# A change to a kernel

A Trainium2 kernel in Tile for eight cores. Each change is traced through the code before it is run; then its result is given, and at the end why.

## The inputs

From the reference program:

~~~python
kernel_name = 'mk_sandwich_d1_jaxref_r8_11794c'
~~~

The reference program's inputs, by name, type and shape, before any split over the cores:

~~~text
L0_attn_x: bfloat16 [8, 1024, 128]
L0_attn_Wq: bfloat16 [128, 128]
L0_attn_Wk: bfloat16 [128, 128]
L0_attn_Wv: bfloat16 [128, 128]
L0_attn_Wo: bfloat16 [128, 128]
L0_attn_bo: bfloat16 [128]
L0_attn_ln_g: bfloat16 [128]
L0_attn_ln_b: bfloat16 [128]
L0_attn_q_gamma: bfloat16 [64]
L0_attn_k_gamma: bfloat16 [64]
L0_ffn_W_up: bfloat16 [64, 1024]
L0_ffn_A_up: bfloat16 [64, 64, 32]
L0_ffn_B_up: bfloat16 [64, 64, 32]
L0_ffn_scale_up: bfloat16 [1]
L0_ffn_bias_up: bfloat16 [4096]
L0_ffn_W_down: bfloat16 [64, 4096]
L0_ffn_A_down: bfloat16 [64, 32, 64]
L0_ffn_B_down: bfloat16 [64, 32, 64]
L0_ffn_scale_down: bfloat16 [1]
L0_ffn_bias_down: bfloat16 [1024]
~~~

## The kernel

This version passes the check below. Lines that stand in the diff are not repeated here, as marked.

~~~python
import math
from concourse import mybir
F = mybir.dt.float32
R = mybir.dt.float32r
H = mybir.dt.float16
B = mybir.dt.bfloat16
I32 = mybir.dt.int32
U32 = mybir.dt.uint32
AF = mybir.ActivationFunctionType
ALU = mybir.AluOpType
AX = mybir.AxisListType
ENG = mybir.EngineType
def input_shard_spec():
    return {"L0_attn_x": (("core_a", "core_b", "hbm"), None, None)}
def col(ap):
    return ap.rearrange("(p o) -> p o", o=1)
def row(ap):
    return ap.rearrange("(o p) -> o p", o=1)
def flat(ap):
    n = len(ap.shape) - 1
    names = " ".join("abcdef"[:n])
    return ap.rearrange("p %s -> p (%s)" % (names, names)) if n > 1 else ap
def kernel(tc, ins, outs):
    nc = tc.nc
    I = {k.replace("L0_attn_", "").replace("L0_ffn_", "f_"): v for k, v in ins.items()}
# ... lines 26 to 37 stand in the diff
    def S(name, shape, dt):
        return sb.tile(shape, dt, name=name, tag=TAGS.get(name, name))
    def PS():
        return psp.tile([128, 1024], F, name="pa", tag="pa")
    def ROT(name, shape, dt):
        return rot.tile(shape, dt, name=name, tag="p")
    x = S("x", [128, 8, 128], B)
    SP.dma_start(out=x[:], in_=I["x"][0].rearrange("(t r) c -> t r c", r=8))
    wqkv = S("wqkv", [128, 3, 128], B)
    for n, w in enumerate(("Wq", "Wk", "Wv")):
        A.dma_start(out=wqkv[:, n], in_=I[w][:, :])
    A.preload_act_table_set("natural_log_exp_and_others")
    lngb = S("lngb", [128, 2], B)
    SP.dma_start(out=lngb[:, 0:1], in_=col(I["ln_g"][:]))
    SP.dma_start(out=lngb[:, 1:2], in_=col(I["ln_b"][:]))
    gq = S("gq", [128, 2], B)
    for h in range(2):
        SP.dma_start(out=gq[64 * h:64 * h + 64, 0:1], in_=col(I["q_gamma"][:]))
        SP.dma_start(out=gq[64 * h:64 * h + 64, 1:2], in_=col(I["k_gamma"][:]))
    wo = S("wo", [128, 128], B)
    SP.dma_start(out=wo[:], in_=I["Wo"][:, :])
    bo = S("bo", [65, 128], B)
    SP.dma_start(out=bo[64:65, :], in_=row(I["bo"][:]))
    wup = S("wup", [64, 1024], B)
    SP.dma_start(out=wup[:], in_=I["f_W_up"][:, :])
    rawt = S("rawt", [128, 4, 2048], B)
    raw = {}
    wdn = S("wdn", [64, 4096], B)
    for n, nm in enumerate(("A_up", "B_up", "B_down", "A_down")):
        for h in range(2):
            SP.dma_start(out=rawt[64 * h:64 * h + 64, n], in_=I["f_" + nm].rearrange("e a b -> e (a b)"))
        raw[nm] = rawt[:, n]
        if n == 1:
            SP.dma_start(out=wdn[:], in_=I["f_W_down"][:, :])
    bup = S("bup", [128, 2, 64], B)
    G.memset(bup[:], 0.0)
    for h in range(2):
        SP.dma_start(out=bup[0:64, h], in_=I["f_bias_up"].rearrange("(o p) -> o p", o=64))
    bdn = S("bdn", [128, 2, 32], B)
    G.memset(bdn[:], 0.0)
    for h in range(2):
        SP.dma_start(out=bdn[0:32, h], in_=I["f_bias_down"].rearrange("(o p) -> o p", o=32))
    scl = S("scl", [128, 2], B)
    SP.dma_start(out=scl[:, 0:1], in_=row(I["f_scale_up"][:]).to_broadcast([128, 1]))
    SP.dma_start(out=scl[:, 1:2], in_=row(I["f_scale_down"][:]).to_broadcast([128, 1]))
    warm_in = S("warm_in", [128, 512], B)
    V.memset(warm_in[:], 0.0)
    idf = S("idf", [128, 128], F)
    G.memset(idf[:], 0.0)
    G.affine_select(out=idf[:], in_=idf[:], compare_op=ALU.not_equal, fill=1.0, base=0, pattern=[[-1, 128]], channel_multiplier=1)
    io = S("io", [128, 128], F)
    G.iota(io[:], pattern=[[1, 128]], base=0, channel_multiplier=0, allow_small_or_imprecise_dtypes=True)
    eps = S("eps", [128, 4], F)
    for n, v in enumerate((1e-10, 1e-18, math.log(8.0), 1e-5)):
        V.memset(eps[:, n:n + 1], v)
    bone = S("bone", [128, 128], R)
    V.memset(bone[:].bitcast(F), 0.0)
    for h in range(2):
        V.memset(bone[64 * h:64 * h + 64, 64 * h:64 * h + 64].bitcast(F), 1.0)
    woa = S("woa", [65, 2, 130], R)
    V.memset(woa[:].bitcast(F), 0.0)
    V.memset(woa[64:65, :, 128:129].bitcast(F), 1.0)
    bvz = S("bvz", [128, 65], F)
    V.memset(bvz[:], 0.0)
    lbd = S("lbd", [128, 2, 64], F)
    V.memset(lbd[:], 0.0)
    va = S("va", [128, 8, 2, 66], R)
    V.memset(va[:, :, :, 64:65].bitcast(F), 1.0)
    idr = S("idr", [128, 128], R)
# ... lines 107 to 117 stand in the diff
    st = S("st", [128, 8, 6], F)
    s = S("s", [128, 8], F)
    nms = S("nms", [128, 8], F)
    def stats(st, mu, var, tmp):
        V.tensor_tensor(tmp, st[:, :, 1], st[:, :, 4], op=ALU.subtract)
        V.tensor_tensor(var, st[:, :, 2], st[:, :, 5], op=ALU.add)
        V.scalar_tensor_tensor(tmp, tmp, 32.0, tmp, ALU.mult, ALU.mult)
        V.tensor_tensor(mu, st[:, :, 1], st[:, :, 4], op=ALU.add)
        V.tensor_tensor(var, var, tmp, op=ALU.add)
        V.tensor_scalar(mu, mu, 0.5, None, ALU.mult)
    gcol = S("gcol", [128, 1], F)
    V.tensor_copy(gcol[:], lngb[:, 0:1])
    wt = PS()
    wtb = wt[:].bitcast(B)
    for n in range(3):
        PE.transpose(wtb[:, 128 * n:128 * n + 128], wqkv[:, n], idb[:])
    wT = S("wT", [128, 3, 128], R)
    A.activation(flat(wT[:]), wtb[:, 0:384], AF.Identity, scale=gcol[:])
    wTb = S("wTb", [128, 3, 128], B)
    A.copy(flat(wTb[:]), wtb[:, 0:384])
# ... lines 138 to 144 stand in the diff
    A.activation(s[:], var[:], AF.Ln, scale=(1.0 + 1e-5) / 128.0, bias=eps[:, 0:1])
    A.activation(s[:], s[:], AF.Exp, scale=-0.5)
    bias = S("bias", [128, 3], F)
    V.tensor_copy(bias[:], bqk[:, 0:3])
    gam = S("gam", [128, 1], F)
    V.tensor_tensor(gam[:], gq[:, 0:1], gq[:, 1:2], op=ALU.mult)
    V.scalar_tensor_tensor(nms[:], mu[:], -1.0, s[:], ALU.mult, ALU.mult)
    xs = S("xs", [128, 8, 128], R)
    for r in (0, 3, 1, 6, 2, 7, 4, 5):
        if r in (3, 6, 7):
            A.activation(xs[:, r], x[:, r], AF.Identity, scale=s[:, r:r + 1], bias=nms[:, r:r + 1])
        else:
            V.tensor_scalar(xs[:, r], x[:, r], mu[:, r:r + 1], s[:, r:r + 1], ALU.subtract, ALU.mult)
    xtp = PS()
    for r in range(8):
        PE.transpose(xtp[:, 128 * r:128 * r + 128].bitcast(R), xs[:, r], idr[:])
    xT = S("xT", [128, 1024], R)
    A.copy(xT[:, 0:512], xtp[:, 0:512])
    V.tensor_copy(xT[:, 512:1024], xtp[:, 512:1024])
    qp, kp = PS(), PS()
    hc = [slice(0, 512), slice(512, 1024)]
    for c in range(2):
        PE.matmul(qp[:, hc[c]], lhsT=wT[:, 0], rhs=xT[:, hc[c]], start=True, stop=True)
        PE.matmul(kp[:, hc[c]], lhsT=wT[:, 1], rhs=xT[:, hc[c]], start=True, stop=True)
    vp = PS()
    for r in range(8):
        PE.matmul(vp[:, 128 * r:128 * r + 128], lhsT=xT[:, 128 * r:128 * r + 128], rhs=wT[:, 2], start=True, stop=True)
    qsq = ROT("qsq", [128, 1024], R)
    ksq = ROT("ksq", [128, 1024], R)
# ... lines 174 to 220 stand in the diff
    wos = S("wos", [64, 2], F)
# ... lines 222 to 237 stand in the diff
        for h in range(2):
            PE.transpose(wb[0:64, 128 * h:128 * h + 128], wo[:, 64 * h:64 * h + 64], idb[:])
        PE.transpose(wb[:, 256:384], wo[:], idb[:])
        for r in range(8):
            PE.transpose(wb[:, 384 + 64 * r:448 + 64 * r], wup[:, 128 * r:128 * r + 128], idb[0:64, 0:64])
    def f_wo_dve():
        wb = hold["w"][:].bitcast(B)
        V.tensor_copy(flat(woc[:]), wb[0:64, 0:256])
        V.tensor_copy(woT[:], wb[:, 256:384])
        V.tensor_copy(flat(wupT[:]), wb[:, 384:896])
        V.tensor_reduce(wos[:], woc[:], axis=AX.X, op=ALU.add)
        V.tensor_copy(bvz[:, 64:65], bias[:, 2:3])
        V.tensor_scalar(wos[:], wos[:], 1.0 / 128, None, ALU.mult)
        for h in range(2):
            V.tensor_scalar(woa[0:64, h, 0:128], woc[:, h], wos[:, h:h + 1], None, ALU.subtract)
    def f_bo():
        w = PS()
        PE.matmul(w[0:65, 0:128], lhsT=bvz[:], rhs=woT[:], start=True, stop=True)
        V.tensor_tensor(bof[64:65, 0:128], w[64:65, 0:128], bo[64:65, :], op=ALU.add)
        V.tensor_reduce(bof[64:65, 128:129], bof[64:65, 0:128], axis=AX.X, op=ALU.add)
        V.tensor_scalar(bof[64:65, 128:129], bof[64:65, 128:129], 1.0 / 128, None, ALU.mult)
        V.tensor_scalar(woa[64:65, 0, 0:128], bof[64:65, 0:128], bof[64:65, 128:129], None, ALU.subtract)
    def f_wd_pe(c):
        w = PS()
        wb = w[:].bitcast(B)
        for o in range(16):
            PE.transpose(wb[:, 64 * o:64 * o + 64], wdn[:, 128 * (16 * c + o):128 * (16 * c + o) + 128], idb[0:64, 0:64])
        V.tensor_copy(flat(wds[:, 16 * c:16 * c + 16]), wb[:, 0:1024])
    def f_wd_place():
        wd4 = wdT[:].rearrange("p (c two) h e -> p c two h e", two=2)
# ... lines 268 to 289 stand in the diff
    t0 = S("t0", [128, 8, 128], F)
    ssa = S("ssa", [128, 8], F)
    ss1 = S("ss1", [128, 8], F)
    rsa = S("rsa", [128, 8], F)
    rs1 = S("rs1", [128, 8], F)
# ... lines 295 to 303 stand in the diff
    def c_evac(g, both):
        if both:
            V.tensor_copy(oT[g][:, 0], acc[g][0:65, 0:512])
            A.copy(oT[g][:, 1], acc[g][0:65, 512:1024])
        else:
            V.tensor_copy(oT[g][:], acc[g][0:65, :].rearrange("p (h q) -> p h q", h=2))
    def c_proj(g, r2):
        yp = PS()
        y4 = yp[:].rearrange("p (r f) -> p r f", r=2)[:, :, 0:260].rearrange("p r (h c) -> p r h c", h=2)
        for r in range(2):
            for h in range(2):
                PE.matmul(y4[:, r, h, :], lhsT=oT[g][:, h, 128 * (2 * r2 + r):128 * (2 * r2 + r) + 128], rhs=woa[:, h, :], start=True, stop=True)
        return y4
    def square(e, src, acc_out):
        if e is A:
            A.activation(junk[:], src, AF.Square, accum_out=acc_out)
        else:
            V.scalar_tensor_tensor(junk2[:], src, 1.0, src, ALU.mult, ALU.mult, accum_out=acc_out)
    def c_comb(g, r2, y4, use_act):
        r0 = 4 * g + 2 * r2
        V.reciprocal(den[:, r0:r0 + 2, :], y4[:, :, :, 128])
        for r in range(2):
            q = r0 + r
            if use_act:
# ... lines 328 to 333 stand in the diff
        A.activation(dst[:, gs], src[:, gs], AF.Ln, scale=1.0 / 128, bias=eps[:, 3:4])
# ... lines 335 to 348 stand in the diff
    def c_xbd(g):
        for hf in range(2):
            for t2 in range(2):
                for k2 in range(2):
                    q = 2 * t2 + k2
                    tb = 2 * hf + t2
# ... lines 355 to 365 stand in the diff
                q = 4 * g + r
                PE.matmul(lg[:, 0:64], lhsT=hilo[:, w, 128 * q:128 * q + 128], rhs=wupT[:, q], start=(g == 0 and w == 0 and r == 0), stop=(g == 1 and w == 1 and r == 3))
# ... lines 368 to 391 stand in the diff
    prev = None
    for g in range(2):
        for kt in range(8):
            sp_ = PS()
            for h in range(2):
                hs = slice(64 * h, 64 * h + 64)
                PE.matmul(sp_[:, hc[h]], lhsT=kT[hs, 128 * kt:128 * kt + 128], rhs=qT[hs, hc[g]], start=True, stop=True)
            p = ROT("p", [128, 2, 512], R)
            for h in range(2):
                A.activation(p[:, h], sp_[:, hc[h]], AF.Exp, scale=rk[:, 2 * kt + h:2 * kt + h + 1])
            if prev is not None:
                if prev[1] == 0:
                    acc[prev[0]] = PS()
                av(*prev)
            prev = (g, kt, p)
            for f in fill.get((g, kt), ()):
# ... lines 408 to 433 stand in the diff
        ix = S("ix" + nm, [128, 8], U32)
        ixf = S("ixf" + nm, [128, 2], F)
        d = S("d" + nm, [128, 1], F)
        pr = S("pr" + nm, [128, 2], F)
        V.max(mx[ps], lgp)
        V.tensor_tensor(d[ps], mx[ps, 0:1], mx[ps, 1:2], op=ALU.subtract)
        A.activation(d[ps], d[ps], AF.Tanh, scale=0.5)
        V.max_index(ix[ps], mx[ps], lgp)
        V.tensor_copy(ixf[ps], ix[ps, 0:2])
        def probs():
            V.tensor_scalar(pr[ps, 0:1], d[ps], 0.5, 0.5, ALU.mult, ALU.add)
            V.tensor_scalar(pr[ps, 1:2], d[ps], -0.5, 0.5, ALU.mult, ALU.add)
            V.tensor_scalar(pr[ps], pr[ps], sc[ps], None, ALU.mult)
            return pr
        return ixf, probs
    al = slice(0, 128)
    ixu, probs = top2(lg[:, 0:64], "u", sclf[:, 0:1], al)
    ohu = S("ohu", [128, 2, 64], H)
    ohs = S("ohs", [128, 2, 64], H)
    for k in range(2):
        V.tensor_scalar(ohu[:, k], io[:, 0:64], ixu[:, k:k + 1], None, ALU.is_equal)
    oT2 = S("oT2", [128, 2, 128], H)
    def up_oh(n, src):
# ... lines 457 to 471 stand in the diff
    Ag = S("Ag", [128, 64, 64], H)
    Bg = S("Bg", [128, 64, 64], H)
    def gather_up(nm, n, dst, c):
        gp = PS()
        g3 = gp[:].rearrange("p (a g) -> p a g", g=64)
        oh = oT2[:, n].rearrange("p (hf t g) -> p hf t g", hf=2, t=2)
        for a in range(16):
            for t2 in range(2):
                PE.matmul(g3[64 * t2:64 * t2 + 64, a, :], lhsT=flat(tab[nm][:, 16 * c + a]), rhs=oh[:, :, t2, :], start=True, stop=True)
        evac(dst[:, 16 * c:16 * c + 16, :], g3)
    gather_up("A_up", 0, Ag, 0)
# ... lines 483 to 494 stand in the diff
        w3 = wpp[:].rearrange("p (g q) -> p g q", q=64)
# ... lines 496 to 502 stand in the diff
        for b in range(2):
            PE.matmul(y3[:, 8 * b:8 * b + 8, :], lhsT=flat(bup[:]), rhs=idb[:, 0:64].unsqueeze(1).to_broadcast([128, 8, 64]), start=True, stop=False, skip_group_check=True)
        for g in range(16):
            PE.matmul(y3[:, g, :], lhsT=flat(wbd[:, 16 * c + g]), rhs=Ag[:, :, 16 * c + g], start=False, stop=True, skip_group_check=True)
        A.activation(flat(ht[:, 16 * c:16 * c + 16, :]), yp[:], AF.Gelu)
    ixo = S("ixo", [128, 4], F)
    ohd = S("ohd", [128, 4, 128], H)
    oTd = S("oTd", [128, 2, 2, 64], H)
    def dn_logits(hf):
        lgp = PS()
        for o in range(64):
            PE.matmul(lgp[:, 0:32], lhsT=flat(wdT[:, o]), rhs=ht[:, 32 * hf:32 * hf + 32, o], start=(o == 0), stop=(o == 63))
        return lgp
    def dn_fold(hf, lgp):
        for t2 in range(2):
            V.tensor_copy(lbd[64 * t2:64 * t2 + 64, hf, 32 * t2:32 * t2 + 32], lgp[64 * t2:64 * t2 + 64, 0:32])
        lg2 = PS()
        ps = slice(64 * hf, 64 * hf + 64)
        PE.matmul(lg2[ps, 0:64], lhsT=lbd[:, hf], rhs=foldf[:], start=True, stop=True)
        return lg2
    def dn_top(hf, lg2):
        ps = slice(64 * hf, 64 * hf + 64)
        ixd, probs = top2(lg2[ps, 0:64], "d%d" % hf, sclf[:, 1:2], ps)
        for w in (1, 0):
            V.tensor_scalar(ixo[ps, 2 * w:2 * w + 2], ixd[ps], offs[ps, w:w + 1], None, ALU.add)
        for k in range(2):
            V.tensor_scalar(ohd[ps, 2 + k], io[ps], ixo[ps, 2 + k:3 + k], None, ALU.is_equal)
        prd = probs()
        for k in range(2):
            V.tensor_scalar(ohd[ps, k], io[ps], ixo[ps, k:k + 1], prd[ps, k:k + 1], ALU.is_equal, ALU.mult)
    def dn_oh(hf):
        ps = slice(64 * hf, 64 * hf + 64)
        op = PS()
        for w in (2, 3, 0, 1):
            rhs = foldh[ps, :] if w < 2 else fold2h[ps].rearrange("p t g -> p (t g)")
            PE.matmul(op[:, 32 * w:32 * w + 32], lhsT=ohd[ps, w], rhs=rhs, start=True, stop=True)
        V.tensor_copy(oTd[:, hf].rearrange("p a b -> p (a b)"), op[:, 0:128])
# ... lines 540 to 555 stand in the diff
        for g in range(8):
            g16 = 8 * c + g
            for u in range(2):
                for t2 in range(2):
# ... lines 560 to 604 stand in the diff
    up_w(2)
    up_y(1)
    up_w(3)
    G.memset(flat(abd[:]).bitcast(F), 0.0)
    l0 = dn_logits(0)
    up_y(2)
    l20 = dn_fold(0, l0)
    up_y(3)
# ... lines 613 to 648 stand in the diff
~~~

## The check

Each version is built for the chip and then run in the instruction-level simulator with its race detector on. The run must end, and the outputs must be finite and agree with the reference within bounds. A version can fail by a data race, a semaphore race, a deadlock, NaN or inf, wrong values, a read of memory that it has not written, or a refusal by the build. The simulator fills memory that was never written with NaN and refuses most reads of bytes that still belong to an earlier tile. Tile gives a tile its slot at its first write; tiles of one tag take their slots in the order in which the code first writes them, while other ready work may be reordered; a deadlock over slots is found when the kernel is built. The race detector takes semaphore waits and drains, with what follows from them, as order. Queue order serves between TensorE's matmuls and transposes, except in the row-tile case below; on another engine it does not order a compute instruction's write after an earlier compute instruction's read, whatever the distance. It also counts as data races, when nothing orders them, two engines on one PSUM bank and 32-partition quadrant, reads included; two matmuls from different row tiles of one tiling mode into one bank and quadrant; and two Pool instructions in which different Q7 cores both read or both write the same 16 partitions, the cores being counted from each operand's start partition. A wait on an engine's compute instruction covers its earlier compute instructions. Most reads of SBUF or PSUM bytes last written under another tensor's name are refused, padding included.

## Change 1, to the kernel above

~~~diff
--- before.py
+++ after.py
@@ -26,12 +26,14 @@
     with tc.sbuf_pool(name="sb", bufs=1) as sb, tc.psum_pool(name="ps", bufs=4) as psp, \
             tc.sbuf_pool(name="rot", bufs=3) as rot:
         with tc.manual_schedule(engines={ENG.PE, ENG.Activation, ENG.DVE, ENG.SP}):
-            body(tc, nc, I, outs[0], sb, psp, rot)
+            with tc.manual_schedule(engines={ENG.Pool}):
+                exchange = body(tc, nc, I, outs[0], sb, psp, rot)
+            exchange()
 def body(tc, nc, I, out, sb, psp, rot):
     V, A, G, PE, SP = nc.vector, nc.scalar, nc.gpsimd, nc.tensor, nc.sync
     TAGS = {}
-    for n, group in enumerate((("rawt", "every"), ("tabu", "abd"), ("wdn", "Bg", "vd"), ("Ag", "Bgd"), ("xs", "y"),
-                               ("xT", "oT0"), ("qb", "oT1"), ("rq", "xn2"), ("kT", "x1"), ("qT", "hilo"), ("wup", "xh"),
+    for n, group in enumerate((("rawt",), ("every0",), ("every1",), ("tabu", "abd"), ("wdn", "Bg", "vd"), ("Ag", "Bgd"), ("xs", "y"),
+                               ("xT", "oT0"), ("qb", "oT1"), ("rq", "xl"), ("kT", "x1"), ("qT", "hilo"), ("wup", "xh"),
                                ("x", "XT"))):
         for g in group:
             TAGS[g] = "t%d" % n
@@ -107,11 +109,42 @@
     V.tensor_copy(idr[:], idf[:])
     idb = S("idb", [128, 128], B)
     V.tensor_copy(idb[:], idf[:])
+    idh = S("idh", [128, 128], H)
+    foldf = S("foldf", [128, 64], F)
+    foldh = S("foldh", [128, 32], H)
+    fold2h = S("fold2h", [128, 2, 16], H)
+    offs = S("offs", [128, 2], F)
+    V.tensor_copy(idh[:], idf[:])
+    V.tensor_tensor(foldf[:], idf[:, 0:64], idf[:, 64:128], op=ALU.add)
+    f4 = idf[:].rearrange("p (t g) -> p t g", t=4)
+    fo = S("fo", [128, 4, 32], F)
+    V.tensor_tensor(fo[:, 0], f4[:, 0], f4[:, 1], op=ALU.add)
+    V.tensor_tensor(fo[:, 1], f4[:, 2], f4[:, 3], op=ALU.add)
+    V.tensor_tensor(foldh[:], fo[:, 0], fo[:, 1], op=ALU.add)
+    V.tensor_tensor(fo[:, 2], f4[:, 0], f4[:, 2], op=ALU.add)
+    V.tensor_tensor(fo[:, 3], f4[:, 1], f4[:, 3], op=ALU.add)
+    fu = fo[:, 2:4].rearrange("p t (g u) -> p t g u", u=2)
+    V.tensor_tensor(fold2h[:], fu[:, :, :, 0], fu[:, :, :, 1], op=ALU.add)
+    V.tensor_reduce(offs[:, 0:1], fo[:, 3], axis=AX.X, op=ALU.add)
+    V.tensor_reduce(offs[:, 1:2], idf[:].rearrange("p (c u) -> p c u", u=2)[:, :, 1], axis=AX.X, op=ALU.add)
+    V.tensor_scalar(offs[:], offs[:], 64.0, None, ALU.mult)
     def warm(n):
         w = PS()
         for _ in range(n):
             PE.matmul(w[:, 0:512], lhsT=warm_in[:, 0:128], rhs=warm_in[:], start=True, stop=True)
-    warm(6)
+    warm(7)
+    tabu = S("tabu", [128, 2, 64, 2, 32], B)
+    G.memset(flat(tabu[:]).bitcast(F), 0.0)
+    wdT = S("wdT", [128, 64, 2, 64], B)
+    xc = S("xc", [128, 8, 128], F)
+    tabd = S("tabd", [128, 2, 32, 2, 64], B)
+    xbd = S("xbd", [128, 64, 4, 32], H)
+    wbd = S("wbd", [128, 64, 2, 64], H)
+    tab = {"A_up": tabu[:, 0], "B_up": tabu[:, 1], "B_down": tabd[:, 0], "A_down": tabd[:, 1]}
+    def tab_copy(e, nm):
+        na = 64 if nm.endswith("up") else 32
+        for h in range(2):
+            e.tensor_copy(tab[nm][64 * h:64 * h + 64, :, h, :], raw[nm][64 * h:64 * h + 64, :].rearrange("p (a b) -> p a b", a=na))
     mu = S("mu", [128, 8], F)
     var = S("var", [128, 8], F)
     tmp8 = S("tmp8", [128, 8], F)
@@ -138,7 +171,7 @@
     bqk = PS()
     for n in range(3):
         PE.matmul(bqk[:, n:n + 1], lhsT=wTb[:, n], rhs=lngb[:, 1:2], start=True, stop=True)
-    warm(8)
+    warm(5)
     for r in range(8):
         V.bn_stats(st[:, r], x[:, r])
     stats(st[:], mu[:], var[:], tmp8[:])
@@ -174,47 +207,35 @@
     kT = S("kT", [128, 1024], R)
     qb = S("qb", [128, 1024], F)
     rq = S("rq", [128, 1024], F)
+    sclf = S("sclf", [128, 2], F)
     qT = S("qT", [128, 1024], R)
     A.activation(qsq[:, hc[0]], qp[:, hc[0]], AF.Square, bias=bias[:, 0:1])
     V.tensor_scalar(qb[:, hc[0]], qp[:, hc[0]], bias[:, 0:1], None, ALU.add)
     A.activation(ksq[:], kp[:], AF.Square, bias=bias[:, 1:2])
     V.tensor_scalar(kT[:], kp[:], bias[:, 1:2], gam[:], ALU.add, ALU.mult)
-    V.tensor_scalar(qb[:, hc[1]], qp[:, hc[1]], bias[:, 0:1], None, ALU.add)
-    G.tensor_tensor(qsq[:, hc[1]], qb[:, hc[1]], qb[:, hc[1]], op=ALU.mult)
     nq = PS()
     PE.matmul(nq[:, hc[0]], lhsT=bone[:], rhs=qsq[:, hc[0]], start=True, stop=True)
-    nk = PS()
     for r in range(8):
-        PE.matmul(nk[:, 2 * r:2 * r + 2], lhsT=ksq[:, 128 * r:128 * r + 128], rhs=bone[:].rearrange("p (h d) -> p h d", h=2)[:, :, 0], start=True, stop=True)
+        PE.matmul(nq[:, 512 + 2 * r:514 + 2 * r], lhsT=ksq[:, 128 * r:128 * r + 128], rhs=bone[:].rearrange("p (h d) -> p h d", h=2)[:, :, 0], start=True, stop=True)
     rk = S("rk", [128, 16], F)
-    def qnorm(c):
-        A.activation(rq[:, hc[c]], nq[:, hc[c]], AF.Ln, bias=eps[:, 1:2])
-        A.activation(rq[:, hc[c]], rq[:, hc[c]], AF.Exp, scale=-0.5)
-        V.scalar_tensor_tensor(qT[:, hc[c]], rq[:, hc[c]], 1.25e7, qb[:, hc[c]], ALU.min, ALU.mult)
-    qnorm(0)
-    V.tensor_scalar(rk[:], nk[:, 0:16], 64e-16, None, ALU.max)
+    A.activation(rq[:, hc[0]], nq[:, hc[0]], AF.Ln, bias=eps[:, 1:2])
+    A.activation(rq[:, hc[0]], rq[:, hc[0]], AF.Exp, scale=-0.5)
+    V.tensor_scalar(rk[:], nq[:, 512:528], 64e-16, None, ALU.max)
     A.activation(rk[:], rk[:], AF.Ln)
     A.activation(rk[:], rk[:], AF.Exp, scale=-0.5, bias=eps[:, 2:3])
+    V.scalar_tensor_tensor(qT[:, hc[0]], rq[:, hc[0]], 1.25e7, qb[:, hc[0]], ALU.min, ALU.mult)
+    V.tensor_scalar(qb[:, hc[1]], qp[:, hc[1]], bias[:, 0:1], None, ALU.add)
     V.tensor_copy(va[:, :, :, 0:64], vp[:].rearrange("p (r h d) -> p r h d", r=8, h=2))
-    tabu = S("tabu", [128, 2, 64, 2, 32], B)
-    G.memset(flat(tabu[:]).bitcast(F), 0.0)
-    wdT = S("wdT", [128, 64, 2, 64], B)
+    V.tensor_copy(sclf[:], scl[:])
     G.memset(flat(wdT[:]).bitcast(F), 0.0)
-    xc = S("xc", [128, 8, 128], F)
-    for r in range(8):
+    G.tensor_tensor(qsq[:, hc[1]], qb[:, hc[1]], qb[:, hc[1]], op=ALU.mult)
+    tab_copy(G, "A_up")
+    for r in range(4):
         G.tensor_scalar(xc[:, r], x[:, r], mu[:, r:r + 1], None, ALU.subtract)
-    tabd = S("tabd", [128, 2, 32, 2, 64], B)
-    G.memset(flat(tabd[:]).bitcast(F), 0.0)
-    tab = {"A_up": tabu[:, 0], "B_up": tabu[:, 1], "B_down": tabd[:, 0], "A_down": tabd[:, 1]}
-    def tab_copy(e, nm):
-        na = 64 if nm.endswith("up") else 32
-        for h in range(2):
-            e.tensor_copy(tab[nm][64 * h:64 * h + 64, :, h, :], raw[nm][64 * h:64 * h + 64, :].rearrange("p (a b) -> p a b", a=na))
-    for nm in ("B_down", "A_down"):
-        tab_copy(G, nm)
-    xbd = S("xbd", [128, 64, 4, 32], H)
+    tab_copy(G, "B_up")
+    for r in range(4, 8):
+        G.tensor_scalar(xc[:, r], x[:, r], mu[:, r:r + 1], None, ALU.subtract)
     G.memset(flat(xbd[:]).bitcast(F), 0.0)
-    wbd = S("wbd", [128, 64, 2, 64], H)
     G.memset(flat(wbd[:]).bitcast(F), 0.0)
     wupT = S("wupT", [128, 8, 64], B)
     woc = S("woc", [64, 2, 128], F)
@@ -222,16 +243,13 @@
     woT = S("woT", [128, 128], F)
     bof = S("bof", [65, 129], F)
     wds = S("wds", [128, 32, 64], B)
-    idh = S("idh", [128, 128], H)
-    foldf = S("foldf", [128, 64], F)
-    foldh = S("foldh", [128, 32], H)
-    fold2h = S("fold2h", [128, 2, 16], H)
-    offs = S("offs", [128, 2], F)
-    sclf = S("sclf", [128, 2], F)
     hold = {}
     def f_q1():
-        PE.matmul(nq[:, hc[1]], lhsT=bone[:], rhs=qsq[:, hc[1]], start=True, stop=True)
-        qnorm(1)
+        nq1 = PS()
+        PE.matmul(nq1[:, 0:512], lhsT=bone[:], rhs=qsq[:, hc[1]], start=True, stop=True)
+        A.activation(rq[:, hc[1]], nq1[:, 0:512], AF.Ln, bias=eps[:, 1:2])
+        A.activation(rq[:, hc[1]], rq[:, hc[1]], AF.Exp, scale=-0.5)
+        V.scalar_tensor_tensor(qT[:, hc[1]], rq[:, hc[1]], 1.25e7, qb[:, hc[1]], ALU.min, ALU.mult)
     def f_wo_pe():
         w = hold["w"] = PS()
         wb = w[:].bitcast(B)
@@ -268,22 +286,6 @@
         for h in range(2):
             for o2 in range(2):
                 V.tensor_copy(wd4[64 * h:64 * h + 64, :, o2, h, :], wds[64 * o2:64 * o2 + 64])
-    def f_const():
-        V.tensor_copy(idh[:], idf[:])
-        V.tensor_tensor(foldf[:], idf[:, 0:64], idf[:, 64:128], op=ALU.add)
-        f4 = idf[:].rearrange("p (t g) -> p t g", t=4)
-        fo = S("fo", [128, 4, 32], F)
-        V.tensor_tensor(fo[:, 0], f4[:, 0], f4[:, 1], op=ALU.add)
-        V.tensor_tensor(fo[:, 1], f4[:, 2], f4[:, 3], op=ALU.add)
-        V.tensor_tensor(foldh[:], fo[:, 0], fo[:, 1], op=ALU.add)
-        V.tensor_tensor(fo[:, 2], f4[:, 0], f4[:, 2], op=ALU.add)
-        V.tensor_tensor(fo[:, 3], f4[:, 1], f4[:, 3], op=ALU.add)
-        fu = fo[:, 2:4].rearrange("p t (g u) -> p t g u", u=2)
-        V.tensor_tensor(fold2h[:], fu[:, :, :, 0], fu[:, :, :, 1], op=ALU.add)
-        V.tensor_reduce(offs[:, 0:1], fo[:, 3], axis=AX.X, op=ALU.add)
-        V.tensor_reduce(offs[:, 1:2], idf[:].rearrange("p (c u) -> p c u", u=2)[:, :, 1], axis=AX.X, op=ALU.add)
-        V.tensor_scalar(offs[:], offs[:], 64.0, None, ALU.mult)
-        V.tensor_copy(sclf[:], scl[:])
     oT = [S("oT%d" % g, [65, 2, 512], R) for g in range(2)]
     den = S("den", [128, 8, 2], F)
     at = S("at", [128, 8, 128], F)
@@ -295,9 +297,9 @@
     junk = S("junk", [128, 128], F)
     junk2 = S("junk2", [128, 128], F)
     x1c = S("x1c", [128, 8, 128], F)
-    xn2 = S("xn2", [128, 8, 128], F)
     x1 = S("x1", [128, 8, 128], F)
     xh = S("xh", [128, 1024], H)
+    xl = S("xl", [128, 1024], H)
     XT = S("XT", [128, 32, 32], H)
     hilo = S("hilo", [128, 2, 1024], H)
     acc = {}
@@ -328,6 +330,8 @@
                 A.activation(t0[:, q], y4[:, r, 0, 0:128], AF.Identity, scale=den[:, q, 0:1])
             else:
                 V.tensor_scalar(t0[:, q], y4[:, r, 0, 0:128], den[:, q, 0:1], None, ALU.mult)
+        for r in range(2):
+            q = r0 + r
             V.scalar_tensor_tensor(at[:, q], y4[:, r, 1, 0:128], den[:, q, 1:2], t0[:, q], ALU.mult, ALU.add)
     def c_rs(g, dst, src):
         gs = slice(4 * g, 4 * g + 4)
@@ -335,14 +339,13 @@
         A.activation(dst[:, gs], dst[:, gs], AF.Exp, scale=-0.5)
     def c_x1c(q):
         V.scalar_tensor_tensor(x1c[:, q], at[:, q], rsa[:, q:q + 1], xc[:, q], ALU.mult, ALU.add)
-    def c_xn2(e, q):
+    def c_hi(e, q):
         if e is A:
-            A.activation(xn2[:, q], x1c[:, q], AF.Identity, scale=rs1[:, q:q + 1])
+            A.activation(xh[:, 128 * q:128 * q + 128], x1c[:, q], AF.Identity, scale=rs1[:, q:q + 1])
         else:
-            e.tensor_scalar(xn2[:, q], x1c[:, q], rs1[:, q:q + 1], None, ALU.mult)
-    def c_xh(g):
-        gs = slice(512 * g, 512 * g + 512)
-        G.tensor_copy(xh[:, gs], flat(xn2[:])[:, gs])
+            e.tensor_scalar(xh[:, 128 * q:128 * q + 128], x1c[:, q], rs1[:, q:q + 1], None, ALU.mult)
+    def c_lo(e, q):
+        e.scalar_tensor_tensor(xl[:, 128 * q:128 * q + 128], x1c[:, q], rs1[:, q:q + 1], xh[:, 128 * q:128 * q + 128], ALU.mult, ALU.subtract)
     def c_xt(g):
         gs = slice(512 * g, 512 * g + 512)
         V.transpose(XT[:].rearrange("p g i -> p i g")[:, 16 * g:16 * g + 16, :], xh[:, gs].rearrange("p (i j) -> p i j", i=16))
@@ -355,11 +358,14 @@
                     G.tensor_copy(xbd[32 * q:32 * q + 32, 32 * hf:32 * hf + 32, q, 16 * g:16 * g + 16], XT[32 * tb:32 * tb + 32, :, 16 * g:16 * g + 16])
     def c_tr(g):
         tp = PS()
-        for r in range(4):
-            PE.transpose(tp[:, 128 * r:128 * r + 128], xn2[:, 4 * g + r], idf[:])
+        tph = tp[:].bitcast(H)
+        for w, src in enumerate((xh, xl)):
+            for r in range(4):
+                q = 4 * g + r
+                PE.transpose(tph[:, 512 * w + 128 * r:512 * w + 128 * r + 128], src[:, 128 * q:128 * q + 128], idh[:])
         gs = slice(512 * g, 512 * g + 512)
-        A.copy(hilo[:, 0, gs], tp[:, 0:512])
-        V.tensor_tensor(hilo[:, 1, gs], tp[:, 0:512], hilo[:, 0, gs], op=ALU.subtract)
+        A.copy(hilo[:, 0, gs], tph[:, 0:512])
+        V.tensor_copy(hilo[:, 1, gs], tph[:, 512:1024])
     def c_logits(g, lg):
         for w in range(2):
             for r in range(4):
@@ -368,24 +374,19 @@
     def f_comb0(r2):
         hold["y"] = c_proj(0, r2)
         c_comb(0, r2, hold["y"], False)
-    def f_sq_a():
-        for q in range(4):
+    def f_sq(q0):
+        for q in (q0, q0 + 1):
             square(V, at[:, q], ssa[:, q:q + 1])
+    def f_x1c():
         c_rs(0, rsa, ssa)
-    def f_x1c():
         for q in range(4):
             c_x1c(q)
-    def f_sq_1():
         for q in range(4):
             square(V, x1c[:, q], ss1[:, q:q + 1])
-        c_rs(0, rs1, ss1)
-        for q in range(4):
-            c_xn2(G, q)
-        c_xh(0)
-    fill = {(0, 0): [f_q1], (0, 1): [f_wo_pe, f_wo_dve], (0, 2): [f_bo], (0, 3): [lambda: f_wd_pe(0)], (0, 4): [lambda: f_wd_pe(1)],
-            (0, 5): [f_wd_place], (0, 6): [lambda: tab_copy(V, "A_up"), lambda: tab_copy(V, "B_up")], (0, 7): [f_const],
-            (1, 0): [lambda: c_evac(0, False)], (1, 2): [lambda: f_comb0(0)], (1, 3): [lambda: f_comb0(1)], (1, 4): [f_sq_a],
-            (1, 5): [f_x1c], (1, 6): [f_sq_1]}
+    fill = {(0, 0): [f_q1], (0, 1): [f_wo_pe, f_wo_dve], (0, 3): [f_bo], (0, 4): [lambda: f_wd_pe(0)], (0, 5): [lambda: f_wd_pe(1)],
+            (0, 6): [f_wd_place],
+            (1, 0): [lambda: c_evac(0, False)], (1, 2): [lambda: f_comb0(0)], (1, 3): [lambda: f_sq(0)], (1, 4): [lambda: f_comb0(2 // 2), lambda: f_sq(2)],
+            (1, 6): [f_x1c]}
     def av(g, kt, p):
         for h in range(2):
             PE.matmul(acc[g][0:65, hc[h]], lhsT=va[:, kt, h, 0:65], rhs=p[:, h], start=(kt == 0), stop=(kt == 7))
@@ -408,26 +409,38 @@
                 f()
     av(*prev)
     c_evac(1, True)
-    c_tr(0)
+    c_rs(0, rs1, ss1)
     ys = [c_proj(1, 0), c_proj(1, 1)]
+    warm(4)
+    for q in range(4):
+        c_hi(G, q)
     for r2 in range(2):
         c_comb(1, r2, ys[r2], True)
+    for q in range(4):
+        c_lo(V, q)
     for q in range(4, 8):
         square(A, at[:, q], ssa[:, q:q + 1])
-    c_xt(0)
-    lg = PS()
-    c_logits(0, lg)
     c_rs(1, rsa, ssa)
+    c_tr(0)
+    warm(3)
     for q in range(4, 8):
         c_x1c(q)
         square(A, x1c[:, q], ss1[:, q:q + 1])
+    lg = PS()
+    c_logits(0, lg)
+    warm(4)
+    c_xt(0)
     c_rs(1, rs1, ss1)
-    for q in (4, 5, 6, 7):
-        c_xn2(A if q % 2 else V, q)
+    for q in (4, 6):
+        c_hi(V, q)
+    for q in (5, 7):
+        c_hi(A, q)
+    for q in (4, 6, 5, 7):
+        c_lo(V, q)
     c_tr(1)
     A.preload_act_table_set("gelu_and_others")
     c_logits(1, lg)
-    c_xh(1)
+    warm(4)
     c_xbd(0)
     def top2(lgp, nm, sc, ps):
         mx = S("mx" + nm, [128, 8], F)
@@ -457,15 +470,20 @@
         otp = PS()
         otph = otp[:].bitcast(H)
         PE.transpose(otph[:, 0:128], flat(src[:]), idh[:])
-        V.tensor_copy(oT2[:, n], otph[:, 0:128])
+        if n == 0:
+            A.copy(oT2[:, n], otph[:, 0:128])
+        else:
+            V.tensor_copy(oT2[:, n], otph[:, 0:128])
     up_oh(0, ohu)
+    c_xt(1)
+    c_xbd(1)
     pru = probs()
     for k in range(2):
         V.tensor_scalar(ohs[:, k], ohu[:, k], pru[:, k:k + 1], None, ALU.mult)
     cnt = [0]
-    def evac(d_, s_):
+    def evac(d_, s_, e=None):
         cnt[0] += 1
-        if cnt[0] % 2:
+        if e is A or (e is None and cnt[0] % 2):
             A.copy(d_, s_)
         else:
             V.tensor_copy(d_, s_)
@@ -483,12 +501,17 @@
     up_oh(1, ohs)
     for c in range(1, 4):
         gather_up("A_up", 0, Ag, c)
-    c_xt(1)
-    c_xbd(1)
     for c in range(4):
         gather_up("B_up", 1, Bg, c)
     for r in range(8):
         G.tensor_scalar(x1[:, r], x1c[:, r], mu[:, r:r + 1], None, ALU.add)
+    x1h = S("x1h", [128, 2, 4, 128], F)
+    for hf in range(2):
+        for rh in range(2):
+            SP.dma_start(out=x1h[64 * rh:64 * rh + 64, hf], in_=x1[64 * hf:64 * hf + 64, 4 * rh:4 * rh + 4])
+    G.memset(flat(tabd[:]).bitcast(F), 0.0)
+    for nm in ("A_down", "B_down"):
+        tab_copy(G, nm)
     ht = S("ht", [128, 64, 64], H)
     def up_w(c):
         wpp = PS()
@@ -496,7 +519,7 @@
         for g in range(16):
             PE.matmul(w3[:, g, :], lhsT=flat(xbd[:, 16 * c + g]), rhs=Bg[:, :, 16 * c + g], start=True, stop=True)
         for t2 in range(2):
-            evac(wbd[64 * t2:64 * t2 + 64, 16 * c:16 * c + 16, t2, :], w3[64 * t2:64 * t2 + 64])
+            evac(wbd[64 * t2:64 * t2 + 64, 16 * c:16 * c + 16, t2, :], w3[64 * t2:64 * t2 + 64], V if t2 or c == 2 else A)
     def up_y(c):
         yp = PS()
         y3 = yp[:].rearrange("p (g o) -> p g o", o=64)
@@ -540,16 +563,17 @@
     Bgd = S("Bgd", [128, 2, 32, 2, 32], H)
     abd = S("abd", [128, 2, 2, 32, 2, 32], H)
     vd = S("vd", [128, 2, 16, 2, 2, 32], H)
+    bdw = flat(bdn[:])
     def gather_dn(nm, w, hf, c):
         gp = PS()
         g4 = gp[:].rearrange("p (a f) -> p a f", f=64)
         for a in range(16):
             PE.matmul(g4[:, a], lhsT=flat(tab[nm][:, 16 * c + a]), rhs=oTd[:, hf, w], start=True, stop=True)
         if w == 0:
-            evac(Bgd[:, hf, 16 * c:16 * c + 16].rearrange("p a k g -> p (a k g)"), gp[:])
+            evac(Bgd[:, hf, 16 * c:16 * c + 16].rearrange("p a k g -> p (a k g)"), gp[:], V if c else A)
         else:
             for u in range(2):
-                evac(abd[64 * u:64 * u + 64, hf, u, 16 * c:16 * c + 16].rearrange("p a k g -> p (a k g)"), gp[64 * u:64 * u + 64, :])
+                evac(abd[64 * u:64 * u + 64, hf, u, 16 * c:16 * c + 16].rearrange("p a k g -> p (a k g)"), gp[64 * u:64 * u + 64, :], V if u else A)
     def dn_v(hf, c):
         vpp = PS()
         v4 = vpp[:].rearrange("p (t g f) -> p t g f", t=2, f=64)
@@ -560,45 +584,43 @@
                     g32 = 2 * g16 + u
                     rs = slice(64 * t2, 64 * t2 + 64)
                     PE.matmul(v4[64 * u:64 * u + 64, t2, g, :], lhsT=ht[rs, 32 * hf + g32, :], rhs=Bgd[rs, hf, :, :, g32].rearrange("p a k -> p k a"), start=True, stop=True)
-        evac(vd[:, hf, 8 * c:8 * c + 8].rearrange("p g t k q -> p t g (k q)"), v4)
+        evac(vd[:, hf, 8 * c:8 * c + 8].rearrange("p g t k q -> p t g (k q)"), v4, V if c else A)
     yd = {}
     def dn_y(hf):
         yd[hf] = PS()
-        y4 = yd[hf][:].rearrange("p (g u o) -> p g u o", u=2, o=32)
-        ps = slice(64 * hf, 64 * hf + 64)
-        for b in range(2):
-            PE.matmul(y4[ps, 8 * b:8 * b + 8], lhsT=flat(bdn[:]), rhs=idb[:, 0:32].unsqueeze(1).unsqueeze(1).to_broadcast([128, 8, 2, 32]), start=True, stop=False, skip_group_check=True)
+        y4 = yd[hf][:, 0:512].rearrange("p (g u o) -> p g u o", u=2, o=16)
+        for rh in range(2):
+            ps = slice(64 * rh, 64 * rh + 64)
+            PE.matmul(y4[ps], lhsT=bdw, rhs=idb[:, 16 * rh:16 * rh + 16].unsqueeze(1).unsqueeze(1).to_broadcast([128, 16, 2, 16]), start=True, stop=False, skip_group_check=True)
         for g in range(16):
             for t2 in range(2):
-                q = 2 * hf + t2
                 for k in range(2):
-                    PE.matmul(y4[32 * q:32 * q + 32, g], lhsT=vd[:, hf, g, t2, k, :], rhs=abd[:, hf, :, :, k, 16 * t2 + g], start=False, stop=(k == 1), skip_group_check=True)
-    y = S("y", [128, 8, 128], F)
-    st2 = S("st2", [128, 8, 6], F)
-    mu2 = S("mu2", [128, 8], F)
-    var2 = S("var2", [128, 8], F)
-    tmp2 = S("tmp2", [128, 8], F)
-    rs2 = S("rs2", [128, 8], F)
-    nm2 = S("nm2", [128, 8], F)
-    fin = S("fin", [128, 8, 128], B)
+                    for rh in range(2):
+                        q = 2 * rh + t2
+                        PE.matmul(y4[32 * q:32 * q + 32, g], lhsT=vd[:, hf, g, t2, k, :], rhs=abd[:, hf, :, 16 * rh:16 * rh + 16, k, 16 * t2 + g], start=False, stop=(k == 1), skip_group_check=True)
+    y = S("y", [128, 2, 4, 128], F)
+    st2 = S("st2", [128, 2, 4, 6], F)
+    mu2 = S("mu2", [128, 2, 4], F)
+    var2 = S("var2", [128, 2, 4], F)
+    tmp2 = S("tmp2", [128, 2, 4], F)
+    rs2 = S("rs2", [128, 2, 4], F)
+    nm2 = S("nm2", [128, 2, 4], F)
+    fin = [S("fin%d" % h, [128, 4, 128], B) for h in range(2)]
     def last(hf):
-        ps = slice(64 * hf, 64 * hf + 64)
-        yT = flat(y[ps]).rearrange("p (o q) -> p o q", o=32)
-        ydt = yd[hf][ps].rearrange("p (t o) -> p o t", o=32)
-        for c in range(2):
-            V.transpose(yT[:, 16 * c:16 * c + 16], ydt[:, 16 * c:16 * c + 16])
-            for r in range(4 * c, 4 * c + 4):
-                V.bn_stats(st2[ps, r], y[ps, r])
-        stats(st2[ps], mu2[ps], var2[ps], tmp2[ps])
-        A.activation(rs2[ps], var2[ps], AF.Ln, scale=1.0 / 128, bias=eps[ps, 3:4])
-        A.activation(rs2[ps], rs2[ps], AF.Exp, scale=-0.5)
-        V.scalar_tensor_tensor(nm2[ps], mu2[ps], -1.0, rs2[ps], ALU.mult, ALU.mult)
-        for r in range(8):
-            if r % 2:
-                V.tensor_scalar(y[ps, r], y[ps, r], mu2[ps, r:r + 1], rs2[ps, r:r + 1], ALU.subtract, ALU.mult)
+        yT = flat(y[:, hf]).rearrange("p (o q) -> p o q", o=16)
+        V.transpose(yT, yd[hf][:, 0:512].rearrange("p (t o) -> p o t", o=16))
+        for r in range(4):
+            V.bn_stats(st2[:, hf, r], y[:, hf, r])
+        stats(st2[:, hf], mu2[:, hf], var2[:, hf], tmp2[:, hf])
+        A.activation(rs2[:, hf], var2[:, hf], AF.Ln, scale=1.0 / 128, bias=eps[:, 3:4])
+        A.activation(rs2[:, hf], rs2[:, hf], AF.Exp, scale=-0.5)
+        V.scalar_tensor_tensor(nm2[:, hf], mu2[:, hf], -1.0, rs2[:, hf], ALU.mult, ALU.mult)
+        for r in range(4):
+            if r % 2 == 0:
+                V.tensor_scalar(y[:, hf, r], y[:, hf, r], mu2[:, hf, r:r + 1], rs2[:, hf, r:r + 1], ALU.subtract, ALU.mult)
             else:
-                A.activation(y[ps, r], y[ps, r], AF.Identity, scale=rs2[ps, r:r + 1], bias=nm2[ps, r:r + 1])
-        V.tensor_tensor(flat(fin[ps]), flat(y[ps]), flat(x1[ps]), op=ALU.add)
+                A.activation(y[:, hf, r], y[:, hf, r], AF.Identity, scale=rs2[:, hf, r:r + 1], bias=nm2[:, hf, r:r + 1])
+        V.tensor_tensor(flat(fin[hf][:]), flat(y[:, hf]), flat(x1h[:, hf]), op=ALU.add)
     up_w(0)
     up_w(1)
     up_y(0)
@@ -613,36 +635,35 @@
     dn_top(0, l20)
     l1 = dn_logits(1)
     dn_oh(0)
+    gather_dn("A_down", 1, 0, 0)
     l21 = dn_fold(1, l1)
-    gather_dn("A_down", 1, 0, 0)
     gather_dn("A_down", 1, 0, 1)
+    gather_dn("B_down", 0, 0, 0)
+    gather_dn("B_down", 0, 0, 1)
     dn_top(1, l21)
     A.preload_act_table_set("natural_log_exp_and_others")
-    gather_dn("B_down", 0, 0, 0)
-    gather_dn("B_down", 0, 0, 1)
+    dn_v(0, 0)
     dn_oh(1)
-    dn_v(0, 0)
     dn_v(0, 1)
     gather_dn("A_down", 1, 1, 0)
+    gather_dn("A_down", 1, 1, 1)
+    gather_dn("B_down", 0, 1, 0)
     dn_y(0)
-    gather_dn("A_down", 1, 1, 1)
-    last(0)
-    gather_dn("B_down", 0, 1, 0)
     gather_dn("B_down", 0, 1, 1)
     dn_v(1, 0)
     dn_v(1, 1)
+    last(0)
     dn_y(1)
     last(1)
-    every = S("every", [128, 8, 1024], B)
-    with tc.collective(replica_groups=[list(range(8))], shared_outs=[every[:]], sems=2) as cc:
+    every = [S("every%d" % h, [128, 8, 512], B) for h in range(2)]
+    def exchange():
+        with tc.collective(replica_groups=[list(range(8))], shared_outs=[e[:] for e in every], sems=2) as cc:
+            for hf in range(2):
+                cc.remote_dma_broadcast_einops(every[hf][:], flat(fin[hf][:]), remote_sem=cc.sems[hf], repeat="R p f -> S p R f")
+            for hf in range(2):
+                cc.wait_inc(cc.sems[hf], 16, acquire=[every[hf][:]])
+        ov = out.rearrange("b (h t e r) c -> h e t b (r c)", h=2, t=64, e=2)
         for hf in range(2):
-            ps = slice(64 * hf, 64 * hf + 64)
-            cc.remote_dma_broadcast_einops(every[ps], flat(fin[ps]), remote_sem=cc.sems[hf], repeat="R p f -> S p R f")
-        for hf in range(2):
-            ps = slice(64 * hf, 64 * hf + 64)
-            cc.wait_inc(cc.sems[hf], 16, acquire=[every[ps]])
-    ov = out.rearrange("b (p r) f -> p b (r f)", p=128)
-    for hf in range(2):
-        ps = slice(64 * hf, 64 * hf + 64)
-        SP.dma_start(out=ov[ps, 0:4], in_=every[ps, 0:4])
-        A.dma_start(out=ov[ps, 4:8], in_=every[ps, 4:8])
+            for rh in range(2):
+                SP.dma_start(out=ov[hf, rh], in_=every[hf][64 * rh:64 * rh + 64])
+    return exchange
~~~

### Trace

**Step 1. Hunks in order.**
- Schedule: Pool joins the fixed-order engines; the collective moves into `exchange`, called outside the inner context. `TAGS`: `rawt`, `every0` and `every1` each get their own tag; `xl` replaces `xn2` beside `rq`.
- Constants (`idh`, `foldf`, `offs`, ...) move to the front; `tabu`, `wdT`, `xc`, `tabd`, `xbd`, `wbd` are created early. Warm counts change.
- q/k norm: `nk` becomes columns 512:528 of `nq`; the second q half uses a new `nq1`.
- Pool order: `wdT`, `qsq`, table copies, `xc`, `xbd`, `wbd`; `tabd` is filled later.
- `xn2` becomes an fp16 pair `xh`/`xl`, transposed with `idh`.
- Tail order changes; evacuations get a named engine.
- `x1h` (new) is filled by SP DMAs; `dn_y`, `last`, `fin`, `every` and the output view are re-laid with row halves on partitions.

**Step 2. The norm PSUM tile.** Is `nq` written and read safely with both norms in it? `PS()` is 1024 fp32, 4096 bytes, two banks. The q norm fills columns 0:512, the k norm 512:528, so they sit in different banks. ScalarE reads `nq[:, hc[0]]` while VectorE reads `nq[:, 512:528]`: different banks, no collision. All these matmuls use K=128, so no row tiles are involved. `nq1[:, 0:512]` is written by its own matmul before `AF.Ln` reads it.

**Step 3. PSUM slots.** Could a fixed order wait on itself? Four slots hold `qp`, `kp`, `vp`, `nq`. The first `sp_` needs one of them to come free, such as that of `qp`, whose readers (`qsq`, both `qb` halves) are issued before the loop. `nq1` can follow `kp`, whose readers are `ksq` and `kT`, also earlier. The first `acc` follows `vp`, read by the `va` copy before the loop. Later `lg` lives across `warm(4)`, the `c_tr(1)` tile and another `warm(4)`: four tiles at once. The next, `otp`, comes after `top2` has issued every read of `lg`. No cycle.

**Step 4. Pool in program order.** Does Pool reach `qsq` in time for `f_q1`? Ahead of it stand memsets, `affine_select` and `iota`, none depending on a later PE result; `qb[:, hc[1]]` is written by VectorE before the loop. After it, `tab_copy(G, "A_up")` waits only for the `rawt` DMAs and Pool's own earlier work. `c_hi(G, q)` waits for `c_rs(0, rs1, ss1)`, whose inputs come from `f_x1c`. `xh` reuses `wup`, last read in `f_wo_pe`. `x1` reuses `kT`, last read in the score loop. `abd` reuses `tabu`, last read by `gather_up("B_up", ...)`, issued earlier. Every wait points backwards.

**Step 5. The fp16 pair.** `c_lo` gives `x1c*rs1 - xh`, written after `xh`. `c_tr` puts four `xh` blocks in fp16 columns 0:512 and four `xl` blocks in 512:1024 of `tph`, which together are 2048 bytes, one bank. Unit step and even runs that start on a 4-byte boundary place each element correctly, as the Trainium skill's page "PSUM — Partial Sum Buffer" states for 2-byte transposes. Both copies read what was written: `hilo[:, 0]` and `hilo[:, 1]` are the same quantities as before, up to rounding. ScalarE and VectorE read that bank under Tile's same-bank serialization.

**Step 6. The re-laid tail.** For `rh=1, t2=0` the output is partitions 64:96, with columns (g, u, 16 outputs 16..31). The bias uses `idb[:, 16:32]`, matching those outputs, and its start matmul covers partitions 64:128. `y4` has 16*2*16 = 512 columns, one bank. The DVE transpose gives partition 64*rh + 32*t2 + t and row r = 4*rh + r'. `x1h` copies `x1[64*hf.., 4*rh..]` to partitions 64*rh, and `b (h t e r) c` uses r=4, e=rh. The indices agree for first and last halves.

**Step 7. SBUF space.** Is there room for the unshared `every` and for `x1h`? Before, `every` (8*1024*2 = 16384 bytes) lay over `rawt` (4*2048*2 = 16384). Now `every0` and `every1` add 8*512*2 = 8192 each, and `x1h` adds 2*4*128*4 = 4096. `fin` is 2048 in both versions, and `xl` sits inside the 4096 of `rq`. Growth is 20480 bytes. Per partition, unpadded:
- `rawt` 16384; `tabu`/`abd`, `wdT`, `tabd`, `xbd`, `wbd` 5*16384 = 81920: 98304.
- `wdn` tag 8192, `Ag` tag 8192, `ht` 8192: 122880.
- tags of `xs`, `xT`, `qb`, `rq`, `kT`, `qT`, 6*4096 = 24576: 147456.
- `xc`, `wds`, `at`, `t0`, `x1c` 20480: 167936. `va` 4224: 172160.
- `x` tag, `wup` tag 4096; `rot` 3*4096 = 12288: 188544.
- `every0`, `every1` 16384; `x1h` 4096; `fin` 2048: 211072.

**Step 8. The remaining tiles.** `wT` 1536, `wTb` 768, `wqkv` 768, `warm_in`, `wupT`, `woc`, `ohd` 4096, `woa` 1040, `junk` and `junk2` 1024: 9232, giving 220304. `idf`, `io`, `bone`, `lbd`, `idr`, `fo`, `woT`, `oT2`, `oTd` at 512: 4608, giving 224912. `wo`, `bo`, `bup`, `idb`, `idh`, `foldf`, `ohu`, `ohs` at 256: 2048, and `bof` 516, `bvz` 260: 227736. The statistics and other small tiles add about 1.5 KiB: about 229290 bytes, near 223.9 KiB.

**Step 9. Against the limit.** The Trainium skill's SBUF page gives 224 KiB active per partition and about 208 KiB, 212992 bytes, usable after the descriptor scratch. The earlier version needs about 229290 - 20480 = 208810 bytes and fits. The new one passes 212992 by about 16 KiB. Even with no scratch, 229376 bytes would leave under 100, less than rounding small tiles to 32 bytes costs. Can a lifetime close this? Both pools are open together with `bufs=1` and `bufs=3`; without `offset=`, as here, only a shared tag shares a slot, and `("rawt",), ("every0",), ("every1",)` removes that sharing. No printed line gives the bytes back.

**Step 10. Weighing.** The PSUM, Pool-order and layout suspicions close on the lines named. The space total does not close; it is independent of schedule and is met while the kernel is built, before any run. The remaining doubt is whether the builder reserves the scratch or packs tags by lifetime. The forecast is a refusal by the build for lack of SBUF.

Verdict before the run: the build refuses it (chance of passing: 40 in 100).

### Result

The version was refused by the build.

~~~text
ValueError: Not enough space for pool "sb" with 208.46875 kb per partition, max_allocated=0 in MemoryType.SB. There was 207.8740234375 kb per partition left
Pool allocated at kernel.py:37
~~~

## Trying a fix

Steps 7 to 9 found it. The 208.46875 kb is `sb` alone, against 207.8740234375 kb; `rot` adds 12 kb. It excludes `t0`, whose default tag equals `rawt`'s `t0`, a slot now read until the late `tab_copy` calls. Sharing slots by lifetime must free about 16.6 kb and move `t0`.

~~~diff
--- before.py
+++ after.py
@@ -33,5 +33,6 @@
     V, A, G, PE, SP = nc.vector, nc.scalar, nc.gpsimd, nc.tensor, nc.sync
     TAGS = {}
-    for n, group in enumerate((("rawt",), ("every0",), ("every1",), ("tabu", "abd"), ("wdn", "Bg", "vd"), ("Ag", "Bgd"), ("xs", "y"),
+    for n, group in enumerate((("rawt", "ht"), ("every0",), ("every1",), ("tabu", "abd"), ("wdn", "Bg", "vd"), ("Ag", "Bgd"), ("xs", "t0", "y"),
+                               ("xc", "x1h"), ("wds", "at"),
                                ("xT", "oT0"), ("qb", "oT1"), ("rq", "xl"), ("kT", "x1"), ("qT", "hilo"), ("wup", "xh"),
                                ("x", "XT"))):
~~~

With `t0` counted, `sb` needs 217568 bytes; sharing removes 8192 for `ht` and 4096 each for `t0`, `x1h` and `at`, leaving 197088, or 209376 with `rot`, under 212863. Each later tile's first write follows the earlier tile's last reader in the code, and `t0` no longer waits for the late `rawt` copies. `every0` and `every1` keep their own slots. The risk left is a fault in the new Pool order or the collective that the refusal hid. Chance of passing: 70 in 100.

The patched version passed the check.

The run confirms that the regrouped tags fit and that nothing hidden stops the check; the patched version was not run on a chip. It cures the fault and undoes no line of the change. It gives up some freedom: the first write of `ht`, for one, must now wait for Pool's late `tab_copy` reads of `rawt`. The deadlock over `t0` was never run alone. The pattern `"t%d"` could still be mended against another such clash.

## Why change 1 failed

The rule comes from the message: pool `sb` must fit in what is left per partition. With `bufs=1`, each distinct tag costs its largest tile. Before the change `every` lay over `rawt` and there was no `x1h`, so the pool needed 192992 bytes.

A second rule decides the order: with `bufs=1`, two tiles of one tag need the first one's last reader before the second one's first write. `rawt` is read by `tab_copy` of `A_down`, which Pool issues after `x1`, and `x1` needs `x1c` and hence `t0`. With enough space this would likely be a slot deadlock (not run). In the starting kernel every `tab_copy` preceded `c_comb`.

On a chip. The build refuses this version, so no program exists and nothing reaches a chip.

On a chip. The build refuses this version, so no program exists and nothing reaches a chip.

The trace in hindsight. The forecast was right. Steps 7 and 9 decided it: lost sharing plus `x1h`, 20480 bytes.

Step 1, "each get their own tag": `rawt` does not, since its tag `t0` is also the default tag of the tile `t0`.

Step 3 leaves out the second `sp_`: it is the third `PS()` after `nq`, and `acc` is the fourth.

Step 4, "Every wait points backwards": `t0` waits for the later `tab_copy` of `rawt`. So the Pool-order suspicion that Step 10 counts as closed stays open. The patched version moves `t0` to another tag, so its pass does not test that wait.

Step 7 counts `t0` in the 20480 of its line with `xc`; it shared `rawt`'s tag, so 16384.

Step 8, "about 229290": 213472 + 12288 = 225760. Its "about 1.5 KiB" for small tiles was a guess; the message implies 2120 bytes.

Step 9, "about 16 KiB" is 12768 bytes with `rot`; the message reports 609 for `sb` alone. "under 100" would be 3616, small tiles already counted, so by these sums the version would fit if no scratch were reserved and the step's "Even with no scratch" argument fails; "208810" is 205280.

The result settles the scratch doubt: roughly 208 kb were available.

To carry over. When a change splits or drops a shared-tag group or adds a tile, re-add the pool's bytes by actual tag string. Check too that generated tag names do not equal a tile's default tag, since that adds a hidden slot sharing whose reads and writes must still be in order.
